# A change to a kernel

A Trainium2 kernel in raw Bass. Each change is traced through the code before it is run; then its result is given, and at the end why.

## The inputs

The reference program's inputs, by name, type and shape:

~~~text
x: float32 [16, 112, 256]
ctx_1024: float32 [16, 375, 256]
condB_tau: float32 [16]
fside_BxS2_0: float32 [16, 375]
L0_xcond_Wq: float32 [256, 256]
L0_xcond_bq: float32 [256]
L0_xcond_Wk: float32 [256, 256]
L0_xcond_bk: float32 [256]
L0_xcond_Wv: float32 [256, 256]
L0_xcond_bv: float32 [256]
L0_xcond_Wo: float32 [256, 256]
L0_xcond_bo: float32 [256]
L0_ffn_router_w: float32 [64, 256]
L0_ffn_e_bias: float32 [64]
L0_ffn_Wg: float32 [64, 256, 128]
L0_ffn_Wu: float32 [64, 256, 128]
L0_ffn_Wd: float32 [64, 128, 256]
L0_ffn_SWg: float32 [256, 256]
L0_ffn_SWu: float32 [256, 256]
L0_ffn_SWd: float32 [256, 256]
L1_xcond_Wq: float32 [256, 256]
L1_xcond_bq: float32 [256]
L1_xcond_Wk: float32 [256, 256]
L1_xcond_bk: float32 [256]
L1_xcond_Wv: float32 [256, 256]
L1_xcond_bv: float32 [256]
L1_xcond_Wo: float32 [256, 256]
L1_xcond_bo: float32 [256]
L1_ffn_Wg: float32 [8, 256]
L1_ffn_W1: float32 [8, 704, 256]
L1_ffn_W2: float32 [8, 256, 704]
L1_ffn_W3: float32 [8, 704, 256]
~~~

## The kernel

This version passes the check below. Parts that the changes do not touch are left out, as marked.

~~~python
from contextlib import ExitStack
import numpy as np
import concourse.bass as bass
import concourse.mybir as mybir
F32 = mybir.dt.float32
I32 = mybir.dt.int32
SP, PE, DVE, ACTE, POOL = mybir.EngineType.SP, mybir.EngineType.PE, mybir.EngineType.DVE, mybir.EngineType.Activation, mybir.EngineType.Pool
ALU = mybir.AluOpType
ACT = mybir.ActivationFunctionType
AX = mybir.AxisListType
P = 128
B, Q, S, D = 16, 112, 375, 256
# ... lines 13 to 24 left out
WIDE = D + 2
class Layer:
    def __init__(self, number, experts, chosen, inner, ring, unroll, all_used):
        self.number, self.E, self.K, self.I, self.ring, self.unroll, self.all_used = number, experts, chosen, inner, ring, unroll, all_used
        self.chunks = [min(P, inner - c) for c in range(0, inner, P)]
# ... lines 30 to 32 left out
        self.turns = (self.tiles - EDGE) // unroll
        self.up = KD * inner
        self.whole = inner // P
        self.cols = 2 * self.up + len(self.chunks) * D
L0 = Layer(0, 64, 8, 128, 8, 8, False)
L1 = Layer(1, 8, 2, 704, 2, 4, True)
LAYERS = (L0, L1)
TT = 256
SURE = TB * L0.K // P // L0.unroll * L0.unroll + EDGE
ROWS_AHEAD = 3
SURE_TURNS = (TB * L0.K // P - EDGE) // L0.unroll
# ... lines 44 to 63 left out
def build(nc, a, acc):
# ... lines 65 to 68 left out
    def sem(name):
        if name not in sems:
            sems[name] = ctx.enter_context(nc.semaphore(name))
        return sems[name]
    with ctx:
# ... lines 74 to 96 left out
        shared_buf = sb("shared_buf", [P, 4 * WIDE + 4 * D + 2 * 6 * P])
        pT = shared_buf[0:KT, 0:2 * QUAD * ST * Q].rearrange("p (u f) -> p u f", u=2 * QUAD)
        xb = [shared_buf[:, 0:4 * w].rearrange("p (u d) -> p u d", u=4) for w in (D, WIDE)]
        yb = shared_buf[:, 4 * WIDE:4 * WIDE + 4 * D].rearrange("p (u d) -> p u d", u=4)
        hT = shared_buf[:, 4 * WIDE + 4 * D:].rearrange("p (u f) -> p u f", u=2)
# ... lines 102 to 106 left out
        xns_buf = sb("xns", [Q, 4 * WIDE])
        xns = xns_buf[:, 0:4 * D].rearrange("p (u d) -> p u d", u=4)
        xns1 = xns_buf[:, :].rearrange("p (u k d) -> p u k d", u=2, k=L1.K)
        ids = sb("ids", [P, 4], I32)
# ... lines 111 to 114 left out
        yg = kept[0:Q, :].rearrange("p (u k d) -> p u k d", u=2, k=L0.K)
# ... lines 116 to 127 left out
        rw = [sb(f"rw{l}", [P, KD, L.E]) for l, L in enumerate(LAYERS)]
# ... lines 129 to 160 left out
        w8 = sb("w8", [Q, B, L0.K])
# ... lines 162 to 181 left out
        slotw = sb("slotw", [1, 2, L0.turns + 1, 8])
        packedf = sb("packedf", [1, 2, L0.turns + 1])
        packed = sb("packed", [1, 2, L0.turns + 1], I32)
# ... lines 185 to 187 left out
        zrow = sb("zrow", [P, WIDE])
# ... lines 189 to 191 left out
        ringbuf = sb("ringbuf", [P, max(L.ring * L.cols for L in LAYERS)])
        ring = [ringbuf[:, 0:L.ring * L.cols].rearrange("p (r c) -> p r c", r=L.ring) for L in LAYERS]
        xs_d = [nc.dram_tensor(f"xs_d{l}", [L.E * L.region + P, w], F32, kind="Internal").ap() for l, (L, w) in enumerate(zip(LAYERS, (D, WIDE)))]
# ... lines 195 to 206 left out
        def table_values(eng, row, first, count, top):
            return nc.values_load_multi_w_load_instructions(
                tabr[0:1, row, bass.ds(first, count)], engines=[eng], min_val=0, max_val=top,
                skip_runtime_bounds_check_because="the table holds rows and columns in range for any routing")[1]
        def counts(eng, row, first, count, top):
            handle = {SP: nc.sync, DVE: nc.vector}[eng]
            held = []
            for k, v in enumerate(table_values(eng, row, first, count, top)):
# ... lines 215 to 218 left out
        count_registers = {SP: [nc.sync.alloc_register(f"count{k}") for k in range(4)], DVE: [nc.vector.alloc_register(f"count{k}") for k in range(4)]}
# ... lines 220 to 242 left out
        s_xns = sem("xn2_copied")
        s_dv = sem("dve_chain")
        s_gat = [[sem(f"gathered{u}_part{p}") for p in range(4)] for u in range(2)]
        s_w8, s_acc, s_add = sem("weights_in_rows"), sem("residual_out"), sem("tile_added")
        s_cmb = sem("combined")
        s_route = sem("route_tables")
        s_tabm, s_tabi, s_tabj = sem("table_rows_mm"), sem("first_tables_in"), sem("other_tables_in")
        s_yrow, s_tiles = sem("output_rows_done"), sem("tiles_read_out")
        s_yi = sem("yidx_copied")
        s_zero, s_zero0 = sem("zeros_written"), sem("region_of_expert_0_zeroed")
        s_wl = [[sem(f"w{l}_in{s}") for s in range(L.ring)] for l, L in enumerate(LAYERS)]
        s_wr = [sem(f"experts{l}_ready") for l in range(2)]
        s_xfirst = [sem(f"first_xtile_in{u}") for u in range(4)]
        s_wfirst = [sem(f"first_w1_in{s}") for s in range(L1.ring)]
        s_xl = [[sem(f"xtile{l}_in{u}") for u in range(4)] for l in range(2)]
        s_yst = [sem(f"ytile_out{u}") for u in range(4)]
# ... lines 259 to 264 stand in the diff
        SH_CREDIT, SEV_CREDIT, SDN_CREDIT, YST_CREDIT = 2, 4, 1, 16
        WKV_IN, WQ_IN, REST_IN = 3 * 16, 16, (4 * 16, 3 * 16)
# ... lines 267 to 273 stand in the diff
                       ("ROW2", 0, 0), ("XT", 1, 4), ("BO", 0, 7), ("Q", 1, 5), ("MAX2", 0, 6)))
        FULL = ((("OT", -1, 4), ("V2", 1, 5), ("XT", 2, 6), ("V0", 1, 7)),
                (("O2T", -1, 4), ("Q", 2, 5), ("OP", -1, 6), ("V1", 1, 7)),
                (("K0", 2, 5), ("RK", -2, 4), ("XT2", -1, 6)),
                (("K1", 2, 4), ("LG", -1, 5)))
        OPENING_FULL = ((("K0", 2, 5),), (("Q", 2, 5),), (("K1", 2, 5),), ()), ((("K0", 2, 5),), (("K1", 2, 5),), (("XT", 2, 5),), (("Q", 2, 5),))
        SECOND_FULL = ((("OT", -1, 4), ("V2", 1, 5), ("V0", 1, 7)),
                       (("O2T", -1, 4), ("XT", 2, 5), ("OP", -1, 6), ("V1", 1, 7)),
                       (("K0", 2, 5), ("Q", 2, 4), ("XT2", -1, 6)),
                       (("K1", 2, 4), ("LG", -1, 5)))
        CLOSING_FULL = ((FULL[0],
                         (("O2T", -1, 1), ("OP", -1, 2), ("V1", 1, 3), ("RK", -2, 1)),
                         (("K0", 2, 1), ("XT2", -1, 3)),
                         (("K1", 2, 1), ("LG", -1, 2))),
                        (FULL[0],
                         (("O2T", -1, 1), ("OP", -1, 2), ("V1", 1, 3)),
# ... lines 290 to 293 left out
        def scattered_by(l, b, u):
            return (b - u) * (8 * LAYERS[l].K) + 16 * LAYERS[l].K + (16 * L0.K * B // 2 if l else 0)
# ... lines 296 to 329 left out
        def _(sp):
# ... lines 331 to 334 left out
            def key_rows(n, u, m):
                sp.wait_ge(ev[f"K{m}"], n + 1)
# ... lines 337 to 358 left out
            def stream(L):
# ... lines 360 to 392 left out
                sp.dma_start(xs_d[L.number][L.E * L.region:, :], zrow[:, 0:WIDE if L.number else D]).then_inc(s_zero, 16)
# ... lines 394 to 401 left out
            def load_tile(l, u, row):
                sp.dma_start(xb[l][:, u, :], xs_d[l][bass.ds(row, P), :]).then_inc(s_xfirst[u] if l else s_xl[0][u], 16)
            def tiles0():
# ... lines 405 to 420 left out
                with sp.Fori(0, L.turns) as i:
# ... lines 422 to 425 left out
            def tiles1():
                L = L1
                for first, count in ((0, B - 1), (B - 1, 1)):
                    sp.wait_ge(ev["OP"], B + first + count)
                    sp.dma_start(acc[first * Q:(first + count) * Q, :].rearrange("(b q) d -> q b d", q=Q), resid[:, first:first + count, :]).then_inc(s_acc, 16)
                for s in range(L.ring):
# ... lines 432 to 440 left out
                with sp.Fori(0, L.E // L.ring - 1) as i:
                    for s in range(L.ring):
                        done = counts(SP, 3, i * L.ring + (TT // 2 + s), 1, L.tiles + 1)[0]
                        sp.wait_ge(s_dn[1], done)
                        hold(sp)
                        sp.dma_start(ring[1][:, s, :], a["we1"][bass.ds(i * L.ring + (L.ring + s), 1)].rearrange("o p f -> (o p) f")).then_inc(s_wl[1][s], 16)
# ... lines 447 to 451 left out
            def scat_count(l, n):
                return 16 * (L0.K * (n if l == 0 else B // 2) + (L1.K * n if l else 0))
# ... lines 454 to 458 left out
        def _(pe):
# ... lines 460 to 470 left out
            def attention(L):
# ... lines 472 to 556 left out
                def idle(count, dst=bank[3]):
                    for _ in range(count):
                        pe.matmul(dst[:, 0:P], ident, ident, start=True, stop=True)
                def bias_rows():
                    project(bank[7][0:Q, 0:D], lambda k: bqkv[l][:, 2, k:k + 1].to_broadcast([P, Q]), lambda k: wo[l][:, k, :]).then_inc(s_bo, 1)
                def first():
# ... lines 563 to 567 left out
                    for j, r, k in FIRST_JOBS[l]:
# ... lines 569 to 577 left out
                        elif j == "FILL":
                            for sm, v in free[k]:
                                wait(pe, sm, v)
                            idle(r, bank[k])
# ... lines 582 to 594 left out
                def body(n, b, u):
# ... lines 596 to 603 left out
                    for i in range(NQ):
# ... lines 605 to 609 left out
                        for j, r, k in jobs_of(l, b)[i]:
# ... lines 611 to 619 left out
                            elif l and r == 2 and b == B - 1 and j in IDLE_FOR:
                                wait(pe, *prev)
                                idle(IDLE_FOR[j], bank[k])
# ... lines 623 to 625 left out
                def last():
                    n = base + B - 1
                    if l:
                        idle(2)
                    job("OT", n, 1, bank[4], [] if l else [(ev["K1"], n + 3)])
                    if l:
                        idle(3)
                    job("O2T", n, 1, bank[4], [(ev["OT"], n + 1)])
                    if l:
                        idle(2)
                    job("OP", n, 1, bank[6], [(ev["O2T"], n + 1)])
                    if l:
                        idle(2)
                    if l == 0:
                        pe.wait_ge(ev["LG"], n)
                        shared_up(0, 0, (0,))
                    job("RK", n - 1, 0, bank[4], [])
                    if l:
                        idle(8)
                    else:
                        shared_up(0, 0, (1,))
                    job("XT2", n, 1, bank[6], [(ev["OP"], n + 1)])
                    if l:
                        idle(2)
                    job("LG", n, 1, bank[5], [])
                    if l == 0:
                        shared_up(0, 1)
                        shared_up(1, 0, (0,))
                    else:
# ... lines 655 to 661 stand in the diff
                        shared_up(1, 1)
                        table_rows()
                        shared_down(1)
                def table_rows():
                    pe.wait_ge(s_route, TABLES_READY[l])
                    if l == 0:
                        pe.wait_ge(s_sh, SH_CREDIT + 3)
                    for r in range(5):
                        for j in range(2):
                            first_bank = bank[TABLE_BANK[l]], (r * 2 + j) * P, P
                            dst, col, width = first_bank if r < 2 else (bank[TABLE_BANK[l] + 1], j * P, P) if r == 2 else (bank[TABLE_BANK[l] + 1], 2 * P + (r - 3) * P + j * (P // 2), P // 2)
                            last = pe.matmul(dst[0:1, col:col + width], tabc[:, r, j:j + 1], ident[:, 0:width], start=True, stop=True)
                        if r in (1, 4):
                            last.then_inc(s_tabm, 1)
                at_first = first()
                bodies(pe, L, body, last)
                return table_rows
# ... lines 679 to 688 left out
            def shared_down(i, free={}):
                pe.wait_ge(s_sh, i * 2 + (2 + SH_CREDIT))
                for k, r in enumerate(quarters(i)):
# ... lines 692 to 702 left out
            def xt(l, t, u, dst):
# ... lines 704 to 707 left out
                for k in range(KD):
                    last = pe.transpose(dst[:, k * P:(k + 1) * P], xb[l][:, u, k * P:(k + 1) * P], ident)
                last.then_inc(s_txt[l], 1)
            def experts0():
# ... lines 712 to 730 left out
                slots = table_values(PE, 1, 0, EDGE, L.ring - 1)
# ... lines 732 to 742 left out
                def turn(i):
                    first = i * L.unroll + EDGE
                    slots8 = pe.snap(word, min_val=0, max_val=8 ** L.unroll - 1)
                    for u in range(L.unroll):
                        body(first + u, u % 4, pe.snap(((slots8 >> 3 * u) & 7) * L.cols))
                        if u == 3:
                            pe.reg_load(word, packed[0:1, 0, bass.ds(i + 1, 1)])
                def turns_from(i):
                    if i < L.turns:
                        with pe.If(end > i * L.unroll + EDGE):
                            turn(i)
                            turns_from(i + 1)
                with pe.Fori(0, SURE_TURNS) as i:
                    turn(i)
                turns_from(SURE_TURNS)
            def experts1(table_rows):
                L = L1
                def columns(first, count):
                    return list(table_values(PE, 1, first, count, (L.ring - 1) * L.cols))
                def gate_up(t, u):
                    pe.wait_ge(s_txe[1], t + 1)
                    pe.wait_ge(s_stage[1], t)
                    chunks(u, staged[:, u % 2], range(2 * L.whole + 1))
                def chunks(u, weights, some):
                    for c in some:
                        dst = chunk(u, c)
                        for k in range(KD):
                            last = pe.matmul(dst, weights[:, k * 2 * L.I + c * P:k * 2 * L.I + (c + 1) * P], xT[:, u % 2, k, :], start=(k == 0), stop=(k == KD - 1))
                        if c in (7, 2 * L.whole):
                            last.then_inc(s_gu[1], 1)
                def down(t, u, col):
                    pe.wait_ge(s_h[1], t * 2 + 2)
                    wait(pe, s_ye[1], t)
                    for c in range(len(L.chunks)):
                        last = pe.matmul(bank[7][:, 0:D], hT[:, u % 2, c * P:(c + 1) * P], ringbuf[:, bass.ds(col + 2 * L.up + c * D, D)],
                                         start=(c == 0), stop=(c == len(L.chunks) - 1))
                    last.then_inc(s_dn[1], 1)
                def body(t, u, behind):
                    gate_up(t, u)
# ... lines 782 to 793 stand in the diff
                xt(1, 1, 1, bank[6])
                for u in range(1, EDGE):
                    body(u, u, col[u - 1])
                end = tiles_end(PE)
                with pe.Fori(0, L.turns) as i:
                    first = i * L.unroll + EDGE
                    with pe.If(first - 1 < end):
                        col = columns(first - 1, L.unroll)
                        for u in range(L.unroll):
                            body(first + u, u % 4, col[u])
            for l in range(2):
                pe.sem_inc(s_dn[l], 1)
            pe.sem_inc(s_sdn, SDN_CREDIT)
            attention(L0)
            experts0()
            shared()
            table_rows = attention(L1)
            experts1(table_rows)
        @block.vector
        def _(dve):
# ... lines 814 to 826 left out
            def close():
                assert chain["n"] <= SPAN, chain["n"]
                after()
                dve.sem_inc(s_dv, SPAN - chain["n"])
                start(0)
            def start(base):
                chain["base"], chain["n"], chain["last"] = base * SPAN, 0, None
# ... lines 834 to 841 left out
            dve.memset(best2[:, L1.K:8], BIG).then_inc(s_ms, 1)
# ... lines 843 to 848 left out
            dve.tensor_scalar(zrow[:, D + 1:WIDE], con[:, C_T:C_T + 1], float(TB), None, ALU.add).then_inc(s_ms, 1)
# ... lines 850 to 858 left out
            def combine(b, u, part, parts=4):
                K = L0.K
                dve.wait_ge(s_gat[u][part], (b - u) * (8 * K // parts) + 16 * K // parts)
                for k in range(K * part // parts, K * (part + 1) // parts):
                    ins = after().scalar_tensor_tensor(at(resid, b), yg[:, u, k, :], at(w8, b)[:, k:k + 1], at(resid, b), ALU.mult, ALU.add)
                    if k < K - 1:
# ... lines 865 to 867 left out
            def attention(L):
                l, E, K = L.number, L.E, L.K
# ... lines 870 to 876 left out
                def job(j, n, b, u, src):
# ... lines 878 to 895 left out
                    elif j == "RK":
                        key, p8 = keys_of(b)
                        link(after().tensor_tensor(key[:, 0:E], src[0:Q, 0:E], run[0:Q, 0:E], ALU.add))
                        after().tensor_tensor(key[:, 0:E], key[:, 0:E], sel[:, 0:E], ALU.mult)
                        link_signal(dve.tensor_tensor(run[:, 0:E], run[:, 0:E], src[:, E:2 * E], ALU.add), ev[j], n + 1)
                    elif j == "SLOT":
                        key, p8 = keys_of(b)
                        if l == 0:
                            link(after().tensor_copy(at(keys, b), key[:, 0:E]))
                        after()
                        hold(dve)
                        link(dve.max(p8[:, :], key[:, 0:E]))
                        if in_layer(b, -2):
                            dve.wait_ge(s_scat[u], scattered_by(l, b - 2, u))
                            hold(dve)
# ... lines 911 to 926 stand in the diff
                        dve.wait_ge(s_lgx, n + 1)
                        link(after().tensor_scalar(sc[:, :], sg[:, :], 1.0, None, ALU.add))
                        link(after().reciprocal(sc[:, :], sc[:, :]))
                        link(after().tensor_tensor(sfc[:, :], sc[:, :], ebias[:, :], ALU.add))
                    elif l == 0 and part == 1:
                        after()
                        hold(dve)
                        for g in range(8):
                            ins = dve.max(g8[:, g, :], sfc[:, g * 8:(g + 1) * 8])
                        link(ins)
                        link(after().tensor_tensor(gs[:, :], g8[:, :, 0], g8[:, :, 1], ALU.add))
                    elif l == 0 and part == 2:
                        after()
                        hold(dve)
                        link(dve.max(g8[:, 0, :], gs[:, :]))
# ... lines 942 to 970 left out
                    elif part == 2:
# ... lines 972 to 974 left out
                        link(after().tensor_copy(best2[:, 0:K], g8[:, 0, 0:K]))
# ... lines 976 to 984 left out
                if l == 0:
                    WORK = ((("OT", -1), ("MAX", 0), ("R0", -2), ("R1", -2)),
                            (("MAX", 0), ("OP", -1), ("MOM2", -1), ("R2", -2), ("R3", -2)),
                            (("MAX", 0), ("RK", -2), ("MOM", 3), ("R4", -2)),
                            (("MAX", 0), ("SLOT", -2), ("W80", -2), ("W81", -2)))
                else:
                    WORK = ((("OT", -1), ("MAX", 0), ("C0", 3), ("C1", 3)),
                            (("MAX", 0), ("OP", -1), ("MOM2", -1), ("R1", -2), ("R2", -2), ("LN2", -1)),
                            (("MAX", 0), ("RK", -2), ("C2", 3), ("C3", 3), ("MOM", 3)),
                            (("MAX", 0), ("SLOT", -2), ("R3", -2), ("W80", -2), ("W81", -2), ("R0", -1)))
# ... lines 995 to 998 left out
                CLOSING_WORK = ((("OT", -1), ("MAX", 0), ("R0", -2), ("R1", -2)),
                                (("R2", -2), ("R3", -2), ("OP", -1), ("MOM2", -1)),
                                (("RK", -2), ("SLOT", -2), ("R4", -2)),
                                (("W80", -2), ("W81", -2), ("R0", -1)))
                def extra(j, n, b, u, k=None):
                    if j[0] == "R" and j[1].isdigit():
                        route(int(j[1]), n)
                    elif j[0] == "C":
                        combine(b, u, int(j[1]))
                    elif j == "MOM":
                        if l == 0 and isinstance(b, int) and b < 4:
                            dve.wait_ge(*((s_x, 16) if b < 3 else (s_xnext, 16)))
                        elif l == 0:
                            dve.wait_ge(s_xrow[u], (b - u - 2) * 8)
                        moments(0, n, at(resid, b))
                    else:
                        job(j, n, b, u, bank[k] if k else None)
# ... lines 1016 to 1028 left out
                def first():
                    opening(SP_ATTN[0])
                    for b in range(3):
                        extra("MOM", base + b, b, b % 2)
# ... lines 1033 to 1036 left out
                    close()
# ... lines 1038 to 1045 left out
                def first1():
                    opening(SP_OPEN)
                    shared_products(2, 0)
                    shared_products(2, 1)
                    for part in range(2):
                        extra(f"C{part}", base, 0, 0)
                    shared_products(3, 0)
                    for part in range(2, 4):
                        extra(f"C{part}", base, 0, 0)
                    extra("MOM", base, 0, 0)
# ... lines 1056 to 1059 left out
                    for part in range(2):
                        extra(f"C{part}", base + 1, 1, 1)
                    close()
                    start(SP_OPEN + 1)
                    shared_rows(3)
                    extra("C2", base + 1, 1, 1)
                    first_maxima(0)
                    extra("C3", base + 1, 1, 1)
                    extra("MOM", base + 1, 1, 1)
                    first_maxima(1)
                    normalise(base + 1, 1)
                    close()
                    start(SP_ATTN[1])
                    first_maxima(2)
                    bias()
                    close()
                def body(n, b, u):
                    start(b + (SP_ATTN[l] + 1))
                    for i in range(NQ):
# ... lines 1079 to 1082 left out
                        for j, r in (OPENING_WORK if l and b == 0 else CLOSING_WORK if l == 0 and b == B - 1 else WORK)[i]:
# ... lines 1084 to 1086 left out
                            elif in_layer(b, r):
                                extra(j, n + r, b + r, (u + r) % 2, home.get(j))
                    close()
                def last():
                    n, b = base + B - 1, B - 1
                    start(SP_ATTN[l] + 17)
                    route_of = ("R0", "R1", "R2", "R3") if l == 0 else ("R0", "R1", "R2")
                    weights = "R4" if l == 0 else "R3"
                    if l == 0:
                        order = [("OT", 0), ("R1", -1), ("R2", -1), ("R3", -1), ("OP", 0), ("MOM2", 0), ("RK", -1), ("SLOT", -1), ("LN2", 0), ("R4", -1), ("H00", 0)]
                        order += [(j, 0) for j in route_of] + [("RK", 0), ("SLOT", 0), ("H01", 0)]
                    else:
                        order = [("OT", 0)] + [(j, -1) for j in route_of[1:]] + [("OP", 0), ("MOM2", 0), ("RK", -1), ("LN2", 0)]
                        order += [("SLOT", -1), (weights, -1), ("W80", -1), ("W81", -1)] + [(j, 0) for j in route_of] + [(weights, 0), ("RK", 0), ("SLOT", 0), ("W80", 0), ("W81", 0)]
                    for j, r in order:
                        if j[0] == "H":
                            shared_products(int(j[1]), int(j[2]))
                        else:
                            extra(j, n + r, b + r if r <= 0 else 0, (r + 1) % 2, {"OT": 4, "OP": 6, "RK": 4}.get(j))
                    close()
                    tables(L)
                    if l == 0:
# ... lines 1109 to 1126 stand in the diff
            def tables(L):
                l, E, K, R = L.number, L.E, L.K, float(L.region)
                start(SP_TAB[l])
                c = C_R1 if l else C_R0
                link(after().tensor_tensor(cnt[:, 0:E], run[:, 0:E], con[:, c:c + E], ALU.subtract))
                def whole(t):
                    link(after().tensor_scalar(t, t, 12582912.0, None, ALU.add))
                    link(after().tensor_scalar(t, t, -12582912.0, None, ALU.add))
                link(after().tensor_scalar(ntile[:, 0:E], cnt[:, 0:E], 127.0 - 63.5, 1.0 / P, ALU.add, ALU.mult))
                whole(ntile[:, 0:E])
                if L.all_used:
                    link(after().tensor_scalar(ntile[:, 0:E], ntile[:, 0:E], 1.0, None, ALU.max))
                link(after().tensor_scalar(act[:, 0:E], ntile[:, 0:E], 0.5, None, ALU.is_gt))
                body = slice(ZEROS, ZEROS + E)
                link(after().scalar_tensor_tensor(cumA[:, body], act[:, 0:E], 1024.0, ntile[:, 0:E], ALU.mult, ALU.add))
# ... lines 1142 to 1148 left out
                whole(arank[:, 0:E])
# ... lines 1150 to 1181 left out
                dve.tensor_scalar(eti[:, :], eti[:, :], L.ring - 1, None, ALU.bitwise_and)
# ... lines 1183 to 1188 left out
                close()
# ... lines 1190 to 1193 left out
            def output_rows(b, pieces=(0, 1, 2, 3)):
                E = L0.E
                for piece in pieces:
                    if piece == 0:
                        link(after().scalar_tensor_tensor(kmax[:, 0:E], at(keys, b), 0.0, back[0:Q, 0:E], ALU.is_gt, ALU.mult))
                    elif piece == 1:
                        link(after().tensor_tensor(kmax[:, 0:E], kmax[:, 0:E], at(keys, b), ALU.add))
                    elif piece == 2:
                        after()
                        hold(dve)
                        link(dve.max(p8o[:, :], kmax[:, 0:E]))
                    else:
                        link_signal(after().tensor_scalar(at(yidx_all, b), p8o[:, :], -1.0, None, ALU.add), s_yrow, b + 1)
            def shared_products(i, m):
                dve.wait_ge(s_ssil, i * 2 + (m + 1))
                if m == 0:
                    wait(dve, s_sdn, (i - 1) * 4 + SDN_CREDIT)
                dve.tensor_tensor(hh[:, m, i % 2 * 4 * Q:(i % 2 + 1) * 4 * Q], sgate[:, m, 0:4 * Q], bank[2 * m + 1][:, 0:4 * Q], ALU.mult).then_inc(s_sh, 1)
            def shared_rows(i, part=(0, 1, 2, 3)):
                for k in part:
                    r = quarters(i)[k]
                    dve.wait_ge(s_sdn, i * 4 + (k + 1 + SDN_CREDIT))
# ... lines 1216 to 1222 stand in the diff
                    wait(dve, s_add, t * 16 - 48)
                    hold(dve)
                    weight_and_ids(u)
                dve.tensor_copy(xT[:, u % 2, :, :].rearrange("p k t -> p (k t)"), src[:, 0:D]).then_inc(s_txe[l], 1)
            def experts0(weights_of_last):
                L = L0
                def stage(t, u, col):
                    if isinstance(t, int) and t < EDGE:
                        dve.wait_ge(s_wr[0], t + 1)
                    dve.wait_ge(s_txt[0], t + 1)
                    wait(dve, s_gu[0], t - 1)
                    dve.tensor_copy(staged0[:, u % 2, :], ringbuf[:, bass.ds(col, 2 * L.up)]).then_inc(s_stage[0], 1)
                def h(t, u):
                    dve.wait_ge(s_sil[0], t + 1)
                    dve.tensor_tensor(hT[:, u % 2, 0:P], sgate[:, u % 2, 0:P], bank[u % 2][:, P:2 * P], ALU.mult).then_inc(s_h[0], 1)
# ... lines 1238 to 1243 left out
                start(SP_LATE)
                for j in range(2):
                    slots = tabr[0:1, 1, EDGE + 2 * j:EDGE + 2 * j + (L.turns + 1) * L.unroll].rearrange("o (i u) -> o i u", u=L.unroll)
                    ins = after().tensor_tensor(slotw[:, j], slots, con[0:1, C_W:C_W + 8].unsqueeze(1).to_broadcast([1, L.turns + 1, L.unroll]), ALU.mult)
# ... lines 1248 to 1250 left out
                close()
                start(SP_PACK)
                shared_rows(0)
                end = tiles_end(DVE)
                slots = table_values(DVE, 1, 0, EDGE + 2, L.ring - 1)
                for u in range(2):
                    xT_ev(0, u, u, bank[2 + u])
                    stage(u, u, slots[u] * L.cols)
                shared_rows(1)
                h(0, 0)
                for u in range(4):
                    body(u, u, slots[u + 2] * L.cols)
                    if u < ROWS_AHEAD:
                        output_rows(u)
                after()
# ... lines 1266 to 1272 stand in the diff
                        body(first + u, u % 4, dve.snap(((slots8 >> 3 * u) & 7) * L.cols))
                        if u == 3:
# ... lines 1275 to 1292 stand in the diff
                            turn(i)
                            turns_from(i + 1)
                turns_from(at_turn)
                dve.memset(rinv[:, :], 0.0).then_inc(s_tiles, 1)
            def experts1():
                L = L1
                four, rest = slice(0, 4 * P), slice(4 * P, 5 * P)
                mixed = slice(5 * P, 6 * P)
                def h(t, u):
                    s = u % 2
                    dve.wait_ge(s_sil[1], t * 2 + 1)
                    dve.tensor_tensor(hT[:, s, four], sgate[:, s, four], bank[s * 3 + 1][:, :], ALU.mult).then_inc(s_h[1], 1)
                    dve.wait_ge(s_sil[1], t * 2 + 2)
                    dve.tensor_tensor(hT[:, s, rest], sgate[:, s, rest], chunk(u, 9), ALU.mult)
                    dve.tensor_tensor(hT[64:P, s, mixed], sgate[64:P, s, mixed], chunk(u, 10)[64:P], ALU.mult).then_inc(s_h[1], 1)
# ... lines 1308 to 1311 left out
                def columns(first, count):
                    cols = table_values(DVE, 1, first, count, (L.ring - 1) * L.cols)
                    return list(zip(cols, counts(DVE, 2, first, count, L.E)))
# ... lines 1315 to 1322 left out
                with dve.Fori(0, L.turns) as i:
# ... lines 1324 to 1328 left out
            weights_of_last = attention(L0)
            experts0(weights_of_last)
# ... lines 1331 to 1333 left out
        def _(act):
            def attention(L):
# ... lines 1336 to 1402 left out
                def zero_rows(b, u):
# ... lines 1404 to 1407 left out
                    elif u % (B // L.E) == 0:
                        act.dma_start(xs_d[l][bass.ds(b * rows, P), :], zrow[:, 0:WIDE]).then_inc(s_zero, 16)
                    if l == 0 and b == B - 4:
                        act.dma_start(xs_d[1][P:L1.region, :].rearrange("(t p) d -> p t d", p=P),
                                      zrow[:, 0:WIDE].unsqueeze(1).to_broadcast([P, L1.region // P - 1, WIDE])).then_inc(s_zero0, 16)
# ... lines 1413 to 1459 left out
                def last():
# ... lines 1461 to 1470 left out
                    if l == 0:
# ... lines 1472 to 1474 left out
                        table_in()
                def table_in():
                    act.wait_ge(s_tabm, 2 * l + 1)
                    act.activation(tabr[0:1, 0:2, :].rearrange("o k t -> o (k t)"), bank[TABLE_BANK[l]][0:1, :], ACT.Copy).then_inc(s_tabi, 1)
                first()
                bodies(act, L, body, last)
                return table_in
# ... lines 1482 to 1485 left out
            def experts0():
# ... lines 1487 to 1507 left out
                def turn(i):
                    for u in range(L.unroll):
                        body(i * L.unroll + (EDGE + u), u % 4)
                def turns_from(i):
                    if i < L.turns:
                        with act.If(end > i * L.unroll + EDGE):
                            turn(i)
                            turns_from(i + 1)
                with act.Fori(0, SURE_TURNS) as i:
                    turn(i)
                turns_from(SURE_TURNS)
            def experts1(table_in):
                L = L1
                def silu(t, u):
                    s = u % 2
                    act.wait_ge(s_gu[1], t * 2 + 1)
                    act.activation(sgate[:, s, 0:4 * P], bank[s * 3][:, :], ACT.Silu).then_inc(s_sil[1], 1)
                    act.wait_ge(s_gu[1], t * 2 + 2)
                    act.activation(sgate[:, s, 4 * P:5 * P], chunk(u, 8), ACT.Silu)
                    act.activation(sgate[64:P, s, 5 * P:6 * P], chunk(u, 10)[0:64], ACT.Silu).then_inc(s_sil[1], 1)
                def y_ev(t, u):
                    act.wait_ge(s_dn[1], t + 2)
                    wait(act, s_add, t * 16 - 48)
                    act.activation(yb[:, u, :], bank[7][:, 0:D], ACT.Identity, scale=gate_w[:, u:u + 1]).then_inc(s_ye[1], 1)
                def body(t, u, behind):
# ... lines 1533 to 1541 stand in the diff
                act.wait_ge(s_tabi, 2)
                act.wait_ge(s_tabj, 2)
                end = tiles_end(ACTE)
                with act.Fori(0, L.turns) as i:
                    first = i * L.unroll + EDGE
                    with act.If(first - 1 < end):
                        for u in range(L.unroll):
                            body(first + u, u % 4, True)
            for u in range(EDGE):
                act.sem_inc(s_yst[u], YST_CREDIT)
            act.wait_ge(s_con, 32)
            act.wait_ge(s_ms, 8)
            attention(L0)
            experts0()
            for i, m in ((2, 0), (2, 1), (3, 0), (3, 1)):
                shared_silu(i, m)
            table_in = attention(L1)
            experts1(table_in)
        @block.gpsimd
        def _(pool):
# ... lines 1562 to 1591 left out
            def copy_rows(L, n, b):
# ... lines 1593 to 1599 left out
                else:
                    for k in range(L.K):
                        pool.tensor_copy(xns1[:, s, k, 0:D], xn2[:, s, :])
                    pool.tensor_scalar(xns1[:, s, :, D + 1], con[0:Q, C_T:C_T + 1].to_broadcast([Q, L.K]), float(b * Q), None, ALU.add).then_inc(s_xns, 1)
            def scatter(L, n, b, first, count):
# ... lines 1605 to 1609 left out
                for k in range(first, first + count):
# ... lines 1611 to 1616 left out
            def gather(b, u, first=0, count=L0.K):
# ... lines 1618 to 1620 left out
                for k in range(first, first + count):
                    pool.indirect_dma_start(yg[:, u, k, :], None, y_d, bass.IndirectOffsetOnAxis(ap=yidx[:, u, k:k + 1], axis=0)).then_inc(s_gat[u][k * 4 // L0.K], 16)
            def attention(L):
# ... lines 1624 to 1700 left out
                def body(n, b):
                    (body1 if l else body0)(n, b)
                    if L.all_used and b == B - 2:
                        for s in range(L.ring):
                            pool.dma_start(ring[l][:, s, :], a[f"we{l}"][s]).then_inc(s_wfirst[s], 16)
                def last():
# ... lines 1707 to 1709 left out
                    scatter(L, n - 1, b - 1, 0, L.K)
# ... lines 1711 to 1713 left out
                    scatter(L, n, b, 0, L.K)
# ... lines 1715 to 1718 left out
            def experts0():
                L = L0
                def load(e, s):
                    pool.dma_start(ring[0][:, s, :], a["we0"][bass.ds(e, 1)].rearrange("o p f -> (o p) f")).then_inc(s_wl[0][s], 16)
                def expert_of(r):
                    return pool.value_load(tabr[0:1, 3, bass.ds(r, 1)], min_val=0, max_val=L.E - 1)
                def loaded(s, count):
                    pool.wait_ge(s_wl[0][s], count)
# ... lines 1727 to 1729 left out
                for s in range(L.ring):
                    load(expert_of(s), s)
                for s in range(L.ring):
                    loaded(s, 16)
                count = pool.value_load(tabr[0:1, 4, 0:1], min_val=1, max_val=L.E)
                with pool.Fori(0, L.E // L.ring - 1) as i:
                    for s in range(L.ring):
                        r = i * L.ring + (L.ring + s)
                        with pool.If(r < count):
                            done = pool.value_load(tabr[0:1, 3, bass.ds(i * L.ring + (TT // 2 + s), 1)], min_val=1, max_val=L.tiles + 1)
                            pool.wait_ge(s_dn[0], done)
                            load(expert_of(r), s)
                        if s:
                            with pool.If(r - 1 < count):
                                loaded(s - 1, i * 16 + 32)
                    with pool.If(i * L.ring + (2 * L.ring - 1) < count):
                        loaded(L.ring - 1, i * 16 + 32)
# ... lines 1747 to 1751 left out
                    pool.wait_ge(done, landed)
                    hold(pool)
            def experts1():
                L = L1
                def load_tile(t, u, row):
                    pool.wait_ge(s_txe[1], t - 3)
                    pool.dma_start(xb[1][:, u, :], xs_d[1][bass.ds(row, P), :]).then_inc(s_xl[1][u], 16)
                def add_tile(t, u):
                    pool.wait_ge(s_ye[1], t + 1)
                    wait(pool, s_add, t * 16)
                    hold(pool)
                    pool.indirect_dma_start(acc, bass.IndirectOffsetOnAxis(ap=ids[:, u:u + 1], axis=0), yb[:, u, :], None, compute_op=ALU.add).then_inc(s_add, 16)
                def rows_of(first):
                    return table_values(POOL, 0, first, EDGE, L.E * L.region)
                pool.wait_ge(s_tabi, 2)
# ... lines 1767 to 1772 stand in the diff
                        add_tile(u - 1, u - 1)
                end = tiles_end(POOL)
                with pool.Fori(0, L.turns) as i:
                    first = i * L.unroll + EDGE
                    with pool.If(first - 1 < end):
                        rows = rows_of(first + EDGE)
                        for u in range(L.unroll):
                            load_tile(first + (EDGE + u), u, rows[u])
                            add_tile(first + (u - 1), (u - 1) % 4)
            attention(L0)
            experts0()
            attention(L1)
            experts1()
def chunks_first(w):
    return np.ascontiguousarray(w.reshape(KD, P, -1).transpose(1, 0, 2))
def layout(i):
# ... lines 1789 to 1809 left out
    cut = [slice(c, c + w) for c, w in zip(range(0, L1.I, P), L1.chunks)]
# ... lines 1811 to 1813 left out
    whole = L1.whole * P
    down = np.concatenate([w2[:, :whole], np.zeros((L1.E, len(L1.chunks) * P - L1.I, D), np.float32), w2[:, whole:]], 1)
# ... lines 1816 to 1828 left out
~~~

## The check

Each version is built for the chip and then run in the instruction-level simulator with its race detector on. The run must end, and the outputs must be finite and agree with the reference within bounds. A version can fail by a data race, a semaphore race, a deadlock, NaN or inf, wrong values, a read of memory that it has not written, or a refusal by the build. The simulator fills memory that was never written with NaN and refuses most reads of bytes that still belong to an earlier tile.

## Change 1, to the kernel above

~~~diff
--- before.py
+++ after.py
@@ -259,6 +259,7 @@
         s_txt, s_txe, s_gu, s_sil, s_h, s_dn, s_ye = ([sem(f"{x}{l}") for l in range(2)] for x in (
             "xtile_T", "xtile_T_ev", "gate_up_mm", "silu_done", "h_done", "down_mm", "y_ev"))
         s_pack = sem("slots_packed")
+        s_ids0 = sem("ids_of_tile_0_taken")
         s_stage = [sem(f"up_weights{l}_staged") for l in range(2)]
         s_sgu, s_ssil, s_sh, s_sdn, s_sev = (sem(x) for x in ("sh_up_mm", "sh_silu", "sh_h", "sh_down_mm", "sh_ev"))
         s_held = [sem(f"held_{e}") for e in ("sync", "vector", "gpsimd")]
@@ -267,7 +268,7 @@
         TABLES_READY = 1, 2
         def quarters(i):
             return 0, 1, 2, 3
-        SP_ATTN, SP_TAB, SP_LATE, SP_PACK, SP_ROWS, SP_LAST, SP_OPEN = (0, 39), (18, 57), 19, 20, 21, (25, 30, 36), 37
+        SP_ATTN, SP_TAB, SP_LATE, SP_PACK, SP_ROWS, SP_OPEN = (0, 36), (18, 54), 19, 20, 21, 34
         FIRST_JOBS = ((("K0", 0, 6), ("V2", 0, 7), ("K1", 0, 6), ("XT", 0, 7), ("Q", 0, 6), ("XT", 1, 7), ("V0", 0, 6), ("V1", 0, 7), ("K0", 1, 6), ("K1", 1, 7), ("ROW0", 0, 0),
                        ("Q", 1, 6), ("BO", 0, 7), ("ROW1", 0, 0), ("MAX0", 0, 6), ("V2", 1, 5), ("V0", 1, 7), ("MAX1", 0, 6), ("ROW2", 0, 0), ("V1", 1, 4), ("XT", 2, 5), ("MAX2", 0, 6)),
                       (("XT", 0, 0), ("Q", 0, 1), ("DOWN3", 0, 4), ("V2", 1, 4), ("ROW0", 0, 0), ("V0", 1, 5), ("MAX0", 0, 6), ("ROW1", 0, 0), ("V1", 1, 7), ("MAX1", 0, 6),
@@ -655,7 +656,7 @@
                         idle(13)
                     job("RK", n, 1, bank[4], [(ev["RK"], n)])
                     if l:
-                        idle(32)
+                        idle(48)
                     if l == 0:
                         shared_up(1, 0, (1,))
                         shared_down(0, {0: (ev["RK"], n + 1)})
@@ -782,12 +783,11 @@
                     xt(1, t + 1, (u + 1) % 4, bank[6])
                     if behind is not None:
                         down(t - 1, (u - 1) % 4, behind)
+                table_rows()
                 xt(1, 0, 0, bank[6])
                 pe.wait_ge(s_txe[1], 1)
                 pe.wait_ge(s_wfirst[0], 16)
-                chunks(0, ring[1][:, 0], range(4))
-                table_rows()
-                chunks(0, ring[1][:, 0], range(4, 2 * L.whole + 1))
+                chunks(0, ring[1][:, 0], range(2 * L.whole + 1))
                 pe.wait_ge(s_tabi, 2)
                 pe.wait_ge(s_tabj, 2)
                 col = columns(0, EDGE - 1)
@@ -911,16 +911,18 @@
                         link_signal(after().tensor_scalar(idx[:, u, :], p8[:, :], -1.0, None, ALU.add), s_idx, n + 1)
                     elif j[:2] == "W8":
                         key, p8 = keys_of(b)
-                        half = int(j[2]) * K // 2
+                        parts = 2 if j[3:] == "" else 4
+                        first_k = int(j[2]) * K // parts
+                        last_part = int(j[2]) == parts - 1
                         after()
-                        for k in range(half, half + K // 2):
+                        for k in range(first_k, first_k + K // parts):
                             into = xns1[:, u, k, D:D + 1] if l else w8row[:, k:k + 1]
                             ins = dve.scalar_tensor_tensor(eq[:, k, 0:E], key[:, 0:E], p8[:, k:k + 1], coef[:, 0:E], ALU.is_equal, ALU.mult, accum_out=into)
-                        if l and half:
+                        if l and last_part:
                             link_signal(ins, s_w8, b + 1)
                         else:
                             link(ins)
-                        if l == 0 and half:
+                        if l == 0 and last_part:
                             link(after().tensor_copy(at(w8, b), w8row[:, 0:K]))
                 def route(part, n):
                     if l == 0 and part == 0:
@@ -1109,18 +1111,17 @@
                         shared_products(1, 1)
                         table_in()
                     else:
+                        table_in()
                         dve.wait_ge(s_txt[1], 1)
-                        weight_and_ids(0)
-                        table_in()
+                        weight_and_ids(0).then_inc(s_ids0, 1)
                 def table_in():
                     dve.wait_ge(s_tabm, 2 * l + 2)
                     other = bank[TABLE_BANK[l] + 1]
                     dve.tensor_copy(tabr[0:1, 2, :], other[0:1, 0:2 * P])
                     halves = other[0:1, 2 * P:4 * P].rearrange("o (k j p) -> o k j p", k=2, j=2)
                     dve.tensor_copy(tabr[0:1, 3:5, :].rearrange("o k (j p) -> o k j p", j=2)[:, :, :, 0:P // 2], halves).then_inc(s_tabj, 1)
-                def weights_of_last(k):
-                    for j, b in ((("W80", B - 2), ("W81", B - 2)), (("R4", B - 1), ("W80", B - 1)), (("W81", B - 1),))[k]:
-                        extra(j, b, b, b % 2)
+                def weights_of_last(j, b):
+                    extra(j, b, b, b % 2)
                 (first1 if l else first)()
                 bodies(dve, L, body, last)
                 return weights_of_last
@@ -1216,7 +1217,7 @@
                     link_signal(after().tensor_tensor(at(resid, i * 4 + r), bank[4 + r][0:Q, 0:D], at(resid, i * 4 + r), ALU.add), s_sev, i * 4 + (k + 1 + SEV_CREDIT))
             def weight_and_ids(u):
                 dve.tensor_copy(gate_w[:, u:u + 1], xb[1][:, u, D:D + 1])
-                dve.tensor_copy(ids[:, u:u + 1], xb[1][:, u, D + 1:WIDE])
+                return dve.tensor_copy(ids[:, u:u + 1], xb[1][:, u, D + 1:WIDE])
             def xT_ev(l, t, u, src):
                 dve.wait_ge(s_txt[l], t + 1)
                 if l:
@@ -1266,7 +1267,7 @@
                 word = dve.alloc_register("slots_ahead")
                 dve.reg_load(word, packed[0:1, 1, 0:1])
                 close()
-                def turn(i, beside=None):
+                def turn(i, beside=None, between=None):
                     first = i * L.unroll + EDGE
                     slots8 = dve.snap(word, min_val=0, max_val=8 ** L.unroll - 1)
                     for u in range(L.unroll):
@@ -1275,18 +1276,20 @@
                             dve.reg_load(word, packed[0:1, 1, bass.ds(i + 1, 1)])
                         if beside and u % 2:
                             beside(u // 2)
-                def rows_turns(first, count, k):
-                    with dve.Fori(0, count) as i:
-                        start(i + (SP_ROWS + first + k))
-                        turn(i + first, lambda piece: output_rows(i + (first + ROWS_AHEAD), (piece,)))
-                        close()
-                at_turn = 0
-                for k, turns in enumerate((4, 4, 5)):
-                    rows_turns(at_turn, turns, k)
-                    at_turn += turns
-                    start(SP_LAST[k])
-                    weights_of_last(k)
+                        elif between and u // 2 < len(between):
+                            weights_of_last(*between[u // 2])
+                def rows_turn(i, between=None):
+                    start(i + SP_ROWS)
+                    turn(i, lambda piece: output_rows(i + ROWS_AHEAD, (piece,)), between)
                     close()
+                with dve.Fori(0, 4) as i:
+                    rows_turn(i)
+                rows_turn(4, [(f"W8{q}q", B - 2) for q in range(4)])
+                rows_turn(5, [("R4", B - 1)] + [(f"W8{q}q", B - 1) for q in range(3)])
+                rows_turn(6, [("W83q", B - 1)])
+                with dve.Fori(0, 6) as i:
+                    rows_turn(i + 7)
+                at_turn = 13
                 def turns_from(i):
                     if i < L.turns:
                         with dve.If(end > i * L.unroll + EDGE):
@@ -1533,9 +1536,9 @@
                     silu(t, u)
                     if behind:
                         y_ev(t - 1, (u - 1) % 4)
+                table_in()
                 act.wait_ge(s_txt[1], 1)
                 act.activation(xT[:, 0, :, :].rearrange("p k t -> p (k t)"), bank[6][:, 0:D], ACT.Copy).then_inc(s_txe[1], 1)
-                table_in()
                 silu(0, 0)
                 for u in range(1, 4):
                     body(u, u, True)
@@ -1767,6 +1770,7 @@
                 pool.wait_ge(s_tabj, 2)
                 rows = rows_of(EDGE)
                 pool.wait_ge(s_acc, 3 * 16)
+                pool.wait_ge(s_ids0, 1)
                 for u in range(EDGE):
                     load_tile(EDGE + u, u, rows[u])
                     if u:
~~~

### Trace

1. Hunks in order.
- New semaphore `s_ids0`.
- Span bases `SP_ATTN`, `SP_TAB`, `SP_OPEN` move and `SP_LAST` goes.
- `idle(32)` becomes `idle(48)` (PE, bank 3).
- PE: `table_rows()` moves before `xt(1, 0, 0, bank[6])`, and the chunks of tile 0 merge.
- DVE: the `W8` job gains quarter parts ("W80q").
- DVE layer 1: `table_in()` runs before `weight_and_ids(0)`, which now signals `s_ids0`; `weights_of_last(j, b)` changes signature.
- `weight_and_ids` returns its last instruction.
- `turn` gains `between`; the 13 row turns are regrouped.
- ACT: `table_in()` moves before the copy into `xT`.
- Pool: `pool.wait_ge(s_ids0, 1)` before its loads.

2. Span numbers. Layer 0 uses 0, bodies 1 to 16, last 17, tables 18, late 19, pack 20. Row spans are `start(i + SP_ROWS)`: the first loop gives 21 to 24, the three plain turns 25, 26 and 27, and the second loop with `i + 7` gives 28 to 33. `SP_OPEN` is 34, `SP_OPEN + 1` is 35, `SP_ATTN[1]` is 36, bodies are 37 to 52, last is 36+17=53, `SP_TAB[1]` is 54. Every number from 0 to 54 occurs once, so each `close()` tops up to the next base. A gap would have hung DVE on `s_dv`; there is none.

3. Row counts. Pieces go to `output_rows(i + ROWS_AHEAD, ...)`: rows 3 to 6, then 7, 8, 9, then 10 to 15. The pack span did rows 0 to 2, so all 16 are covered in order and `s_yrow` still rises by one each. `at_turn = 13` equals `SURE_TURNS` = (112-4)//8 = 13. Tile indices in plain turns are 36, 44, 52, so the `t < EDGE` branch in `stage` stays off. The `reg_load` of `packed[..., i + 1]` follows the snap of the old word at each turn's start.

4. Does `between` run every part? Odd u takes `beside(u // 2)`; even u gives indices 0 to 3. Turn 4 runs W80q to W83q of B-2; turn 5 runs R4, W80q, W81q, W82q of B-1; turn 6 at u=0 runs W83q. "W80q" reaches `job` because it begins with neither R nor C and is not "MOM"; "R4" has a digit second and goes to `route`. The order among these is the old one.

5. Quarter arithmetic. For "W80q" `parts` is 4 and K//4 is 2: k = 0-1, 2-3, 4-5, 6-7. For plain "W80" and "W81" `parts` is 2, giving 0-3 and 4-7 for layer 0 and 0 and 1 for layer 1, as before. `last_part` holds only for the final part, so `s_w8` is signalled once per row and the copy to `w8` comes after all eight columns.

6. Could R4 of B-1 overwrite `coef`, or W80q of B-1 overwrite `w8row`, while B-2 still uses it? The Trainium skill (VectorE) warns that a same-engine read-after-write needs a semaphore. The `w8row` copy of B-2 is `link(after().tensor_copy(...))`, and turn 4's `close()` calls `after()`. Each new W8 part calls `after()`, and links sit on each group's last instruction. Row pieces write `kmax`, `p8o`, `yidx_all`, none of which W8 uses. The inside of R4 is left out; it ran in the same sequence before.

7. Links per span: turn 4 has 3 row links plus 4 quarter links plus one copy, 8 in all; an attention body carries many more under the same SPAN assertion.

8. Table order on PE and ACT. PE: `table_rows` waits `s_route` >= 2, sent by DVE's `tables(L1)`, which precedes DVE's `table_in`. It raises `s_tabm` to 3 and 4. ACT's `table_in` needs 3, then ACT waits `s_txt[1]` >= 1, which PE sends from `xt` right after. PE then waits `s_txe[1]` >= 1 from ACT. DVE needs `s_tabm` 4, then `s_txt[1]` 1. Pool's `s_ids0` follows from DVE. The first `xt` formerly preceded the tables, so its tile cannot depend on them. No cycle appears.

9. Banks. `TABLE_BANK[1]` is left out. In the old order `xt` had written bank 6 and chunks 0-3 bank 0 before the tables, and chunks 4-10 wrote their banks after them without waiting for `s_tabi`; the pair can therefore only avoid 0, 1 and 2. The merged chunks thus stay clear, and `body(1)` still follows the waits on `s_tabi` and `s_tabj`. Were those banks still being read when `table_rows` starts earlier? RK is read by DVE before `tables`, and DVE waits `s_lgx` for LG before its route, both ahead of `s_route`. The longer idle on bank 3 is PE's own writing, in program order.

10. Does the earlier `table_in` overwrite `tabr` while layer 0 readers still use it? PE and ACT read it earlier in their own streams. Pool is past layer 0, since DVE's layer 1 SLOT waits on `s_scat` counts that include layer 1 scatters. SP's layer 1 attention work comes after its layer 0 tiles; its exact waits are left out.

11. `ids` and `xb[1][:, 0]`. Formerly `s_tabj` 2 implied that DVE had taken them. Now `s_tabj` fires earlier. Pool's `load_tile(4, 0, ...)` waits only `s_txe[1]` >= 1, sent by ACT, which says nothing about DVE's read of columns D to WIDE. The added `pool.wait_ge(s_ids0, 1)` stands before that load and before `add_tile(0, 0)`; the increment is on the second copy, and the first copy precedes it on a strict FIFO queue. That closes both uses.

12. `gate_w[:, 0]` is read by ACT in `y_ev(0)`. ACT waits `s_dn[1]` >= 2, PE's `down` waits `s_h[1]` >= 2, and DVE sends that from `h(0, 0)`, after `weight_and_ids(0)` in its stream. Tile 4's overwrite of `ids` waits `s_add` >= 16, which follows the first add. Ordered both ways.

13. Forecast: no fault is found. The riskiest new access is Pool's reload of `xb[1][:, 0]` against DVE's later read, closed by `pool.wait_ge(s_ids0, 1)`. What remains open is the hidden table bank and SP's layer 1 waits.

Verdict before the run: it passes the check (chance of passing: 85 in 100).

### Result

The version passed the check. It also gave the right result on a Trainium2 chip.

## Why change 1 passed

A near version failed with a data race:

~~~text
RaceCondition: Single-core race (core 0)
WRITE(shared_buf) without proper synchronization with prior op READ(shared_buf) which is DVE instruction #2221, but this WRITE is only synchronized with DVE instructions through #2220. The current op is SDMA packets on SWDGE queue 0 (qPoolDynamic) engines 0,1,2,3,4,5,6,7,8,9,10,11,12,13,14,15 (#322 on engine 0).
Prior Instruction I-17331 : DVE TensorCopy wait:S[xtile_T1]>=1 out=[dt.float32@gate_w_set:[[4, 128], [1, 1]]] in=[dt.float32@shared_buf_set+256:[[3592, 128], [1, 1]]] 
[cut]
~~~

From that version to this one:

~~~diff
--- before.py
+++ after.py
@@ -260,4 +260,5 @@
             "xtile_T", "xtile_T_ev", "gate_up_mm", "silu_done", "h_done", "down_mm", "y_ev"))
         s_pack = sem("slots_packed")
+        s_ids0 = sem("ids_of_tile_0_taken")
         s_stage = [sem(f"up_weights{l}_staged") for l in range(2)]
         s_sgu, s_ssil, s_sh, s_sdn, s_sev = (sem(x) for x in ("sh_up_mm", "sh_silu", "sh_h", "sh_down_mm", "sh_ev"))
@@ -1113,5 +1114,5 @@
                         table_in()
                         dve.wait_ge(s_txt[1], 1)
-                        weight_and_ids(0)
+                        weight_and_ids(0).then_inc(s_ids0, 1)
                 def table_in():
                     dve.wait_ge(s_tabm, 2 * l + 2)
@@ -1217,5 +1218,5 @@
             def weight_and_ids(u):
                 dve.tensor_copy(gate_w[:, u:u + 1], xb[1][:, u, D:D + 1])
-                dve.tensor_copy(ids[:, u:u + 1], xb[1][:, u, D + 1:WIDE])
+                return dve.tensor_copy(ids[:, u:u + 1], xb[1][:, u, D + 1:WIDE])
             def xT_ev(l, t, u, src):
                 dve.wait_ge(s_txt[l], t + 1)
@@ -1770,4 +1771,5 @@
                 rows = rows_of(EDGE)
                 pool.wait_ge(s_acc, 3 * 16)
+                pool.wait_ge(s_ids0, 1)
                 for u in range(EDGE):
                     load_tile(EDGE + u, u, rows[u])
~~~

The change moves DVE's `table_in()` ahead of `weight_and_ids(0)`. In the old order the `s_tabj` increment came after both copies out of `xb[1][:, 0, D:WIDE]`, so Pool's `pool.wait_ge(s_tabj, 2)` also covered them. In the new order `s_tabj` reaches 2 before those copies, and `s_txe[1]` for tile 0 comes from ACT, which does not wait for those copies. Pool's `load_tile(EDGE + u, u, rows[u])` at u = 0 rewrites that slot.

The near version lacks only the `s_ids0` lines and the `return` in `weight_and_ids` that the increment needs. Its message names this pair: a DVE TensorCopy into `gate_w`, waiting `xtile_T1` >= 1 and reading `shared_buf` at +256, which is column D of slot 0, against a write on SWDGE queue 0. The write was synchronized with DVE only through #2220, one instruction short of the read #2221.

Here `weight_and_ids(0).then_inc(s_ids0, 1)` signals on the second copy, and `pool.wait_ge(s_ids0, 1)` stands before the loads. The Trainium skill's PSUM page states that engine-attached increments fire on completion and that the VectorE queue is strict FIFO, so the first copy is covered too. The deciding rule, that a write needs proper synchronization with the prior read, comes from the message.

The trace in hindsight. The forecast was right. Step 11 decided it: it found that `s_tabj` no longer covers the copies, that `s_txe[1]` comes from ACT, and that `s_ids0` closes both uses. Step 8's "Pool's `s_ids0` follows from DVE" fits the printed waits. Span numbers 0 to 54, the 16 output rows and the quarter columns recount correctly.
One ground in step 9 does not hold as cited: the only printed `dve.wait_ge(s_lgx, n + 1)` stands under `if l == 0 and part == 0:`, so it says nothing of layer 1, whose route is partly left out.
Step 6 left the inside of R4 unseen, step 7 compared with attention bodies whose links are only partly printed, step 9 inferred the table bank, and step 10 left SP's exact layer 1 waits open. The pass settles for the simulator that none of these raised a fault in this run; the correct chip result is one further run.

To carry over. When a change moves a signal ahead of reads that it used to follow, list every waiter that relied on it for those reads, and check that a new increment on the last read is awaited before the buffer is rewritten.
